# A change to a kernel

A Trainium2 kernel in raw Bass. Each change is traced through the code before it is run; then its result is given, and at the end why.

## The inputs

From the reference program:

~~~python
kernel_name = 'mk_conv_seq_d1_conv_nchw16_5d5294'
~~~

The reference program's inputs, by name, type and shape:

~~~text
x: float32 [16, 16, 197, 768]
L0_conv_down_w: float32 [192, 768]
L0_conv_down_b: float32 [192]
L0_conv_ldw_w: float32 [192, 1, 3, 3]
L0_conv_lpw_w: float32 [192, 192]
L0_conv_lnorm_g: float32 [192]
L0_conv_lnorm_b: float32 [192]
L0_conv_tdw_w: float32 [192, 1, 3]
L0_conv_tpw_w: float32 [192, 192]
L0_conv_tmlp_w1: float32 [384, 192]
L0_conv_tmlp_b1: float32 [384]
L0_conv_tmlp_w2: float32 [192, 384]
L0_conv_tmlp_b2: float32 [192]
L0_conv_tnorm_g: float32 [192]
L0_conv_tnorm_b: float32 [192]
L0_conv_attn_in_w: float32 [576, 192]
L0_conv_attn_in_b: float32 [576]
L0_conv_attn_out_w: float32 [192, 192]
L0_conv_attn_out_b: float32 [192]
L0_conv_aproj_w: float32 [192, 192]
L0_conv_aproj_b: float32 [192]
L0_conv_anorm_g: float32 [192]
L0_conv_anorm_b: float32 [192]
L0_conv_gate_w1: float32 [192, 384]
L0_conv_gate_b1: float32 [192]
L0_conv_gate_w2: float32 [576, 192]
L0_conv_gate_b2: float32 [576]
L0_conv_up_w: float32 [768, 192]
L0_conv_up_b: float32 [768]
L0_conv_cls_w: float32 [768, 192]
L0_conv_cls_b: float32 [768]
~~~

## The kernel

This version passes the check below. Parts that the changes do not touch are left out, as marked.

~~~python
from contextlib import ExitStack
import concourse.bass as bass
from concourse import mybir
F32 = mybir.dt.float32
U32 = mybir.dt.uint32
ACT = mybir.ActivationFunctionType
ALU = mybir.AluOpType
AX = mybir.AxisListType
B, T, SIDE, C, A = 16, 16, 14, 768, 192
HW = SIDE * SIDE
PT = 2 * HW
HA = A // 2
KC = C // 128
PAIRS = T // 2
NPAIR = B * PAIRS
HID = 2 * A
KH = HID // 128
TOPK, HEADS = 8, 4
DH = A // HEADS
NANC = T * TOPK
EPS = 1e-5
PITCH = SIDE + 1
FP = PITCH * PITCH
GUARD = PITCH + 1
# ... lines 25 to 49 left out
def after(engine, clip, step):
    steps = CHAIN[engine]
    return clip * len(steps) + (steps.index(step) + 1)
def build(nc, xp, xcls, wdown, w96, wsetup, wcls, w2, aout, v96, v48, v128, consts, out, outcls):
    ds = bass.ds
    with ExitStack() as ctx:
        def sb(name, shape, dt=F32):
            return ctx.enter_context(nc.sbuf_tensor(name, shape, dt))
        def sem(name):
            return ctx.enter_context(nc.semaphore(name))
        WD = sb("WD", [128, KC, A])
# ... lines 61 to 65 left out
        VH = sb("VH", [DH, 3, HEADS])
        VP = sb("VP", [128, KH + 2 * KC])
        CST = sb("CST", [128, 2, 128])
        ONES = sb("ONES", [HA, 128])
        EPSC = sb("EPSC", [HA, 1])
# ... lines 71 to 74 left out
        def vec(name):
            a, m = V96[name]
            return VA[:, a:a + m]
        LPW, UP, AIN = wt("lpw", A), wt("up", C), wt("attn_in", 3 * A)
        APR, GW1, GW2 = wt("aproj", A), wt("gate1", A), wt("gate2", 3 * A)
        LDW = vec("ldw").rearrange("p (h k) -> p h k", k=9)
        TDW = vec("tdw").rearrange("p (h k) -> p h k", k=3)
        IDENT, MASK = CST[:, 0, :], CST[:, 1, :]
        XA = sb("XA", [128, KC, PT])
        XC = sb("XC", [128, KC, PT])
        PH = sb("PH", [HA, 2, GUARD + 4 * FP + 2])
        DL = sb("DL", [HA, 2, T + 2, HW])
        NRM = sb("NRM", [HA, 4, PAIRS, PT])
        CV = sb("CV", [HA, 2, 2 * FP])
        TV = sb("TV", [HA, 2, PT])
# ... lines 90 to 95 stand in the diff
        RY = sb("RY", [HA, 2, PT])
        RT = sb("RT", [HA, 2, PT])
        FT = sb("FT", [HA, 2, PT])
        FU = sb("FU", [HA, 2, 2, PT])
        FS = sb("FS", [HA, 2, B * T])
        MX = sb("MX", [1, 2, TOPK])
# ... lines 102 to 108 stand in the diff
        VV = sb("VV", [NANC, A])
        S = sb("S", [NANC, HEADS, NANC])
        ST = sb("ST", [NANC, HEADS, NANC])
        SM = sb("SM", [NANC, 3, HEADS])
        OH = sb("OH", [DH, HEADS, NANC])
        A1 = sb("A1", [HA, 2, NANC])
        A2 = sb("A2", [HA, 2, NANC])
        XCN = sb("XCN", [HA, 2, NANC])
        ASQ = sb("ASQ", [HA, 2, NANC])
        AY = sb("AY", [HA, NANC])
        AT = sb("AT", [HA, NANC])
        Z = sb("Z", [HA, 2, NANC])
        GIN = sb("GIN", [HA, 4])
        GH = sb("GH", [HA, 2])
        GT = sb("GT", [HA, 6])
        GM = sb("GM", [HA, 2])
        GG = sb("GG", [HA, 6])
        GB = sb("GB", [HA, 6])
        GC = sb("GC", [HA, 2])
        PS = ctx.enter_context(nc.psum_tensor("PS", [128, 8, 512], F32))
# ... lines 129 to 134 left out
        xa_loaded = [sem(f"xa_loaded{h}") for h in range(2)]
        xc_loaded = [sem(f"xc_loaded{h}") for h in range(2)]
        stored = [sem(f"stored{h}") for h in range(2)]
# ... lines 138 to 143 stand in the diff
        topk_step = sem("topk_step")
        gathered = sem("gathered")
        conv_taps = sem("conv_taps")
        conv_gelu = sem("conv_gelu")
        tconv_taps = sem("tconv_taps")
        tconv_gelu = sem("tconv_gelu")
# ... lines 150 to 160 left out
        newton_a = sem("newton_a")
# ... lines 162 to 164 left out
        weighted = sem("weighted")
        fused = sem("fused")
        scattered = sem("scattered")
        up_done = sem("up_done")
        resid = sem("resid")
        chain_pe = sem("chain_pe")
        chain_act = sem("chain_act")
        chain_dve = sem("chain_dve")
# ... lines 173 to 183 left out
        def halves(bank, n=PT, p=HA):
            return PS[0:p, bank:bank + 2, 0:n]
        def ph_base(slot):
            return GUARD + slot * (2 * FP)
# ... lines 188 to 190 left out
        def frame2(tile, start):
            v = tile[:, :, ds(start, FP)]
            return v.rearrange("p h (r c) -> p h r c", c=PITCH)[:, :, 0:SIDE, 0:SIDE]
        def rows(tile, half, start):
            v = tile[:, half, ds(start, SPAN)]
            return v.rearrange("p (r c) -> p r c", c=PITCH)[:, :, 0:SIDE]
# ... lines 197 to 237 left out
        def _(pe):
            setup = XC[0:HA].rearrange("p k n -> p (k n)")
            TPW = setup[:, 0:2 * A].rearrange("p (h c) -> p h c", h=2)
# ... lines 241 to 243 left out
            for m in range(2):
                for h in range(2):
                    mm = nc.tensor.matmul(PS[0:HA, m, 0:HID], TPW[:, h, HA * m:HA * m + HA], W1T[:, h, :],
                                          start=(h == 0), stop=(h == 1))
                mm.then_inc(setup_pe, 1)
            b2 = vec("mlp_b2")
            for h in range(2):
                mm = nc.tensor.matmul(PS[0:HA, 2, 0:1], ONES[:, 0:HA], b2[:, h:h + 1], start=(h == 0), stop=(h == 1))
            mm.then_inc(setup_pe, 1)
            pe.sem_inc(xa_used, 2)
            for done in (w1_done, w2_done, stats_done):
# ... lines 255 to 263 stand in the diff
                        mm = nc.tensor.matmul(PS[0:HA, m, 0:PT], WD[:, k, HA * m:HA * m + HA], XA[:, k, :],
# ... lines 265 to 270 stand in the diff
                for m in range(2):
                    for h in range(2):
                        mm = nc.tensor.matmul(PS[0:HA, 2 + m, 0:PT], LPW[:, h, HA * m:HA * m + HA], GL[:, h, :],
                                              start=(h == 0), stop=(h == 1))
                mm.then_inc(lpw_done, 1)
            def salience(s):
# ... lines 277 to 288 stand in the diff
                    mm.then_inc(w1_done, 1)
            def transition(s):
                pe.wait_ge(local_out, s + 1)
                for k in range(KH):
                    pe.wait_ge(h_ready, KH * s + (KH + k + 1))
                    for m in range(2):
# ... lines 295 to 355 stand in the diff
                for m in range(2):
                    for q in range(4):
# ... lines 358 to 403 stand in the diff
            pe.wait_ge(cls_mean, 1)
            WC = XC[0:HA].rearrange("p k n -> p (k n)")[:, 0:2 * C].rearrange("p (h n) -> p h n", h=2)
            for m in range(KC):
                pe.wait_ge(resid, KC * NPAIR + 2)
                if m >= 2:
                    pe.wait_ge(cls_out, m - 1)
                for h in range(2):
                    mm = nc.tensor.matmul(PS[:, 4 + m % 2, 0:B * T], WC[:, h, 128 * m:128 * m + 128], FS[:, h, :],
                                          start=(h == 0), stop=(h == 1))
                mm.then_inc(cls_mm, 1)
        @block.scalar
        def _(act):
# ... lines 416 to 421 left out
            def take_ph(s, j):
                act.wait_ge(xa_used, 2 * s + 4)
                act.wait_ge(gathered, s)
                hold(act, delta_ready, 2 * s)
                for h in range(2):
                    nc.scalar.activation(window(PH, h, ph_base(j & 1)),
                                         PS[0:HA, h, 0:PT].rearrange("p (f r c) -> p f r c", f=2, c=SIDE),
                                         ACT.Identity, bias=vec("down_b")[:, h:h + 1]).then_inc(ph_ready, 1)
            def take_abs(s, b, j):
                act.wait_ge(delta_ready, 2 * s + 2)
                hold(act, abs_summed, s)
                for h in range(2):
                    nc.scalar.activation(AD[:, h, :], DL[:, h, ds(2 * j + 1, 2), :].rearrange("p f n -> p (f n)"), ACT.Abs,
                                         accum_out=DPS[:, h, b & 1, ds(j, 1)]).then_inc(abs_ready, 1)
            def take_local(s, j):
                act.wait_ge(lpw_done, s + 1)
                hold(act, fused, s + 1)
                nc.scalar.activation(NRM[:, 0:2, j, :], halves(2), ACT.Identity).then_inc(local_out, 1)
                act.wait_ge(local_out, s + 1)
                hold(act, sq_summed, 2 * s + 1)
                nc.scalar.activation(SQ[:], NRM[:, 0:2, j, :], ACT.Square).then_inc(sq_ready, 1)
            def gelus(s):
                act.wait_ge(tconv_taps, 6 * s + 6)
                nc.scalar.activation(TV[:], TV[:], ACT.Gelu).then_inc(tconv_gelu, 1)
                act.wait_ge(w2_done, s + 1)
                for m in range(KH):
                    act.wait_ge(w1_done, KH * s + (m + 2))
                    nc.scalar.activation(H1[:, m, :], PS[:, (0, 1, 6)[m], 0:PT], ACT.Gelu,
                                         bias=VP[:, m:m + 1]).then_inc(h_ready, 1)
            def take_transition(s, j):
                hold(act, w2_done, s + 2)
                for h in range(2):
                    nc.scalar.activation(NRM[:, 2 + h, j, :], PS[0:HA, 2 + h, 0:PT], ACT.Identity,
                                         bias=vec("mlp_b2")[:, h:h + 1]).then_inc(trans_out, 1)
# ... lines 456 to 458 left out
            def conv_gelus(s):
                act.wait_ge(conv_taps, 18 * s + 18)
                act.wait_ge(lpw_done, s)
                for h in range(2):
                    nc.scalar.activation(GL[:, h, :].rearrange("p (f r c) -> p f r c", f=2, c=SIDE),
                                         window(CV, h, 0), ACT.Gelu).then_inc(conv_gelu, 1)
            def rsqrts(s):
                act.wait_ge(stats_done, s + 2)
                act.wait_ge(normed, s + 1)
# ... lines 468 to 519 stand in the diff
            pool.memset(DL[:, :, 0, :], 0.0).then_inc(consts_set, 1)
            pool.memset(DL[:, :, T + 1, :], 0.0).then_inc(consts_set, 1)
            for done in (gathered, sq_summed, scattered):
                pool.sem_inc(done, 1)
            pool.wait_ge(consts_set, 4)
            def sum_abs(s):
                pool.wait_ge(abs_ready, 2 * s + 2)
                pool.wait_ge(sal_ready, s)
                nc.gpsimd.tensor_tensor(ADS[:], AD[:, 0, :], AD[:, 1, :], ALU.add).then_inc(abs_summed, 1)
            def sum_squares(s, n):
# ... lines 530 to 554 stand in the diff
            sum_abs(0)
            gather(0, 0, 0)
            with pool.Fori(1, PAIRS) as j:
# ... lines 558 to 561 left out
            with pool.Fori(1, B) as b:
# ... lines 563 to 580 left out
        def _(dve):
# ... lines 582 to 597 left out
            for h in range(2):
                v.tensor_scalar(LPW[:, h, :], LPW[:, h, :], WM[0:HA, h:h + 1], None, ALU.subtract)
            for k in range(KH):
                v.tensor_scalar(W2[:, k, :], W2[:, k, :], WM[:, 2 + k:3 + k], None, ALU.subtract).then_inc(setup_dve, 1)
            dve.wait_ge(setup_pe, 3)
            v.tensor_tensor(vec("mlp_b2"), vec("mlp_b2"), PS[0:HA, 2, 0:1].to_broadcast([HA, 2]), ALU.subtract).then_inc(setup_dve, 1)
            def delta(s, b, j):
                dve.wait_ge(ph_ready, 2 * s + 2)
                here = ph_base(j & 1)
                before = here if isinstance(j, int) and j == 0 else ph_base(1 - (j & 1)) + FP
# ... lines 608 to 613 stand in the diff
                for k in range(3):
                    for h in range(2):
                        src = DL[:, h, ds(2 * j + k, 2), :].rearrange("p f n -> p (f n)")
                        if k == 0:
                            tap = v.tensor_scalar(TV[:, h, :], src, TDW[:, h, 0:1], None, ALU.mult)
                        else:
                            dve.wait_ge(tconv_taps, 6 * s + (2 * k + h - 1))
# ... lines 621 to 636 stand in the diff
            def frame_sums(k):
                dve.wait_ge(scattered, k + 2)
                v.tensor_reduce(FS[:, :, ds(2 * k, 2)], FU[:, k & 1, :, :].rearrange("p h (f n) -> p h f n", f=2), AX.X, ALU.add)
            def residual(k, m):
                dve.wait_ge(up_done, KC * k + (m + 1 + 2 * KC))
                if m % HK == 0:
                    dve.wait_ge(xc_loaded[m // HK], 16 * k + 16)
                v.scalar_tensor_tensor(out=XC[:, m, :], in0=PS[:, 4 + m % 2, 0:PT], scalar=VP[:, KH + m:KH + m + 1],
                                       in1=XC[:, m, :], op0=ALU.add, op1=ALU.add).then_inc(resid, 1)
            def topk(s):
                hold(dve, sal_ready, s + 1)
                for f in range(2):
                    sal = PS[0:1, 7, f * HW:(f + 1) * HW]
                    v.max(MX[:, f, :], sal).then_inc(topk_step, 1)
                for f in range(2):
                    sal = PS[0:1, 7, f * HW:(f + 1) * HW]
                    hold(dve, topk_step, 5 * s + 2)
                    v.max_index(IDN[:, f * TOPK:(f + 1) * TOPK], MX[:, f, :], sal).then_inc(topk_step, 1)
                dve.wait_ge(topk_step, 5 * s + 4)
                v.tensor_copy(IDX[0:1, s & (2 * PAIRS - 1), :], IDN[:]).then_inc(topk_step, 1)
            def fuse(k, j):
                dve.wait_ge(up_done, KC * k + KC)
                for h in range(2):
                    v.tensor_scalar(FT[:, h, :], NRM[:, 2 + h, j, :], GG[:, 2 + h:3 + h], GC[:, h:h + 1],
                                    ALU.mult, ALU.add).then_inc(weighted, 1)
                for h in range(2):
                    dve.wait_ge(weighted, 2 * k + (h + 1))
                    last = v.scalar_tensor_tensor(out=FU[:, k & 1, h, :], in0=NRM[:, h, j, :], scalar=GG[:, h:h + 1],
                                                  in1=FT[:, h, :], op0=ALU.mult, op1=ALU.add)
                last.then_inc(fused, 1)
            def finalize(s, j):
                dve.wait_ge(rs_square, s + 1)
                v.scalar_tensor_tensor(out=RT[:], in0=halves(6), scalar=EPSC[:], in1=RT[:],
                                       op0=ALU.add, op1=ALU.mult).then_inc(newton_a, 1)
                dve.wait_ge(newton_a, s + 2)
                v.tensor_scalar(RT[:], RT[:], -0.5, 1.5, ALU.mult, ALU.add).then_inc(newton_b, 1)
                dve.wait_ge(newton_b, s + 1)
                v.tensor_tensor(RY[:], RY[:], RT[:], ALU.mult).then_inc(newton_c, 1)
                dve.wait_ge(newton_c, s + 1)
                for n in range(2):
# ... lines 677 to 793 stand in the diff
            for m in range(KC):
                dve.wait_ge(cls_mm, m + 1)
                v.scalar_tensor_tensor(out=XK[:, m, :], in0=PS[:, 4 + m % 2, 0:B * T],
                                       scalar=VP[:, KH + KC + m:KH + KC + m + 1], in1=XK[:, m, :],
                                       op0=ALU.add, op1=ALU.add).then_inc(cls_out, 1)
# ... lines 799 to 842 left out
~~~

## The check

Each version is built for the chip and then run in the instruction-level simulator with its race detector on. The run must end, and the outputs must be finite and agree with the reference within bounds. A version can fail by a data race, a semaphore race, a deadlock, NaN or inf, wrong values, a read of memory that it has not written, or a refusal by the build. The simulator fills memory that was never written with NaN and refuses most reads of bytes that still belong to an earlier tile.

## Change 1, to the kernel above

~~~diff
--- before.py
+++ after.py
@@ -90,6 +90,7 @@
         GL = sb("GL", [HA, 2, PT])
         H1 = sb("H1", [128, KH, PT])
         AD = sb("AD", [HA, 2, PT])
+        PD = sb("PD", [HA, 2, 2, PT])
         ADS = sb("ADS", [HA, PT])
         SQ = sb("SQ", [HA, 2, PT])
         SQS = sb("SQS", [HA, 2, PT])
@@ -102,7 +103,7 @@
         IDN = sb("IDN", [1, 2 * TOPK], U32)
         IDX = sb("IDX", [1, 2 * PAIRS, 2 * TOPK], U32)
         DPS = sb("DPS", [HA, 2, 2, PAIRS])
-        G = sb("G", [HA, 2, 4, NANC])
+        G = sb("G", [HA, 2, 2, NANC])
         TOK = sb("TOK", [HA, 2, NANC])
         QH = sb("QH", [DH, HEADS, NANC])
         KHD = sb("KHD", [DH, HEADS, NANC])
@@ -138,6 +139,7 @@
         xa_used = sem("xa_used")
         ph_ready = sem("ph_ready")
         delta_ready = sem("delta_ready")
+        ph_delta = sem("ph_delta")
         abs_ready = sem("abs_ready")
         abs_summed = sem("abs_summed")
         sal_ready = sem("sal_ready")
@@ -255,9 +257,10 @@
                 pe.sem_inc(done, 1)
             pe.wait_ge(setup_act, 1)
             pe.wait_ge(setup_dve, 7)
-            def down(s):
+            def down_start(s):
                 pe.wait_ge(h_ready, KH * s)
-                for k in range(KC):
+            def down_blocks(s, blocks):
+                for k in blocks:
                     if k % HK == 0:
                         pe.wait_ge(xa_loaded[k // HK], 16 * s + 16)
                     for m in range(2):
@@ -265,6 +268,9 @@
                                               start=(k == 0), stop=(k == KC - 1))
                     if k % HK == HK - 1:
                         mm.then_inc(xa_used, 1)
+            def down(s):
+                down_start(s)
+                down_blocks(s, range(KC))
             def local(s):
                 pe.wait_ge(conv_gelu, 2 * s + 2)
                 pe.wait_ge(trans_out, 2 * s + 1)
@@ -277,12 +283,13 @@
                 pe.wait_ge(abs_summed, s + 1)
                 pe.wait_ge(newton_a, s)
                 nc.tensor.matmul(PS[0:1, 7, 0:PT], ONES[:, 0:1], ADS[:], start=True, stop=True).then_inc(sal_ready, 1)
-            def hidden(s, with_a):
-                pe.wait_ge(tconv_gelu, s + 1)
-                if with_a:
-                    pe.wait_ge(ph_ready, 2 * s + 4)
-                pe.wait_ge(newton_a, s + 1)
-                for m in range(KH):
+            def hidden(s, blocks=range(KH), with_a=True):
+                if blocks[0] == 0:
+                    pe.wait_ge(tconv_gelu, s + 1)
+                    if with_a:
+                        pe.wait_ge(ph_ready, 2 * s + 4)
+                    pe.wait_ge(newton_a, s + 1)
+                for m in blocks:
                     for h in range(2):
                         mm = nc.tensor.matmul(PS[:, (0, 1, 6)[m], 0:PT], W1P[:, h, 128 * m:128 * m + 128], TV[:, h, :],
                                               start=(h == 0), stop=(h == 1))
@@ -295,61 +302,72 @@
                         mm = nc.tensor.matmul(PS[0:HA, 2 + m, 0:PT], W2[:, k, HA * m:HA * m + HA], H1[:, k, :],
                                               start=(k == 0), stop=(k == KH - 1))
                 mm.then_inc(w2_done, 1)
-            def stats(s, with_a):
+            def stats(s, with_a=True):
                 for n in range(2):
                     pe.wait_ge(sq_summed, 2 * s + (n + 2))
                     if n and with_a:
                         pe.wait_ge(topk_step, 5 * s + 10)
                     mm = nc.tensor.matmul(PS[0:HA, 6 + n, 0:PT], ONES[:, 0:HA], SQS[:, n, :], start=True, stop=True)
                 mm.then_inc(stats_done, 1)
-            def up(k):
+            def up_block(k, m):
+                pe.wait_ge(resid, KC * k + (m + 1))
+                for h in range(2):
+                    mm = nc.tensor.matmul(PS[:, 4 + m % 2, 0:PT], UP[:, h, 128 * m:128 * m + 128],
+                                          FU[:, k & 1, h, :], start=(h == 0), stop=(h == 1))
+                mm.then_inc(up_done, 1)
+            def up(k, s=None):
                 pe.wait_ge(scattered, k + 2)
                 for m in range(KC):
-                    pe.wait_ge(resid, KC * k + (m + 1))
-                    for h in range(2):
-                        mm = nc.tensor.matmul(PS[:, 4 + m % 2, 0:PT], UP[:, h, 128 * m:128 * m + 128],
-                                              FU[:, k & 1, h, :], start=(h == 0), stop=(h == 1))
-                    mm.then_inc(up_done, 1)
-            def chain(c):
+                    up_block(k, m)
+                    if s is not None and m == 1:
+                        salience(s)
+            def heads(c):
                 pe.wait_ge(resid, KC * PAIRS * c + 2)
                 pe.wait_ge(chain_dve, after("dve", c, "tok"))
                 for part in range(2):
                     for hd in range(HEADS):
                         col = part * A + hd * DH
                         for h in range(2):
-                            mm = nc.tensor.matmul(PS[0:DH, 4 + part, hd * NANC:(hd + 1) * NANC],
-                                                  AIN[:, h, col:col + DH], TOK[:, h, :], start=(h == 0), stop=(h == 1))
+                            mm = nc.tensor.matmul(PS[0:DH, 4 + part, hd * NANC:(hd + 1) * NANC], AIN[:, h, col:col + DH],
+                                                  TOK[:, h, :], start=(h == 0), stop=(h == 1))
                 mm.then_inc(chain_pe, 1)
+            def values(c):
                 pe.wait_ge(chain_dve, after("dve", c, "q"))
                 for h in range(2):
                     mm = nc.tensor.matmul(PS[:, 4, 0:A], TOK[:, h, :], AIN[:, h, 2 * A:3 * A], start=(h == 0), stop=(h == 1))
                 mm.then_inc(chain_pe, 1)
+            def scores(c):
                 pe.wait_ge(chain_dve, after("dve", c, "k"))
                 for hd in range(HEADS):
                     mm = nc.tensor.matmul(PS[:, 5, hd * NANC:(hd + 1) * NANC], QH[:, hd, :], KHD[:, hd, :], start=True, stop=True)
                 mm.then_inc(chain_pe, 1)
+            def turn(c):
                 pe.wait_ge(chain_act, after("act", c, "v"))
                 pe.wait_ge(chain_dve, after("dve", c, "prob"))
                 for hd in range(HEADS):
                     mm = nc.tensor.transpose(PS[:, 4, hd * NANC:(hd + 1) * NANC], S[:, hd, :], IDENT)
                 mm.then_inc(chain_pe, 1)
+            def mix(c):
                 pe.wait_ge(chain_dve, after("dve", c, "turned"))
                 for hd in range(HEADS):
                     mm = nc.tensor.matmul(PS[0:DH, 5, hd * NANC:(hd + 1) * NANC], VV[:, hd * DH:(hd + 1) * DH], ST[:, hd, :],
                                           start=True, stop=True)
                 mm.then_inc(chain_pe, 1)
+            def attn_out(c):
                 pe.wait_ge(chain_dve, after("dve", c, "mixed"))
                 for m in range(2):
                     for hd in range(HEADS):
                         mm = nc.tensor.matmul(PS[0:HA, 4, m * NANC:(m + 1) * NANC], AOUT[:, hd, HA * m:HA * m + HA],
                                               OH[:, hd, :], start=(hd == 0), stop=(hd == HEADS - 1))
                 mm.then_inc(chain_pe, 1)
+            def anchors(c):
                 pe.wait_ge(chain_dve, after("dve", c, "out"))
                 for m in range(2):
                     for h in range(2):
                         mm = nc.tensor.matmul(PS[0:HA, 5, m * NANC:(m + 1) * NANC], APR[:, h, HA * m:HA * m + HA],
                                               A1[:, h, :], start=(h == 0), stop=(h == 1))
                 mm.then_inc(chain_pe, 1)
+            def mean_gate1(c):
                 pe.wait_ge(chain_dve, after("dve", c, "ap_scaled"))
                 for h in range(2):
                     nc.tensor.matmul(PS[0:HA, 4, 0:NANC], ONES[:, 0:HA], A2[:, h, :], start=(h == 0), stop=(h == 1))
@@ -358,46 +376,78 @@
                         mm = nc.tensor.matmul(PS[0:HA, 4, 256 + m:257 + m], GW1[:, q, HA * m:HA * m + HA],
                                               GIN[:, q:q + 1], start=(q == 0), stop=(q == 3))
                 mm.then_inc(chain_pe, 1)
+            def anchor_var(c):
                 pe.wait_ge(chain_act, after("act", c, "square"))
                 for h in range(2):
                     mm = nc.tensor.matmul(PS[0:HA, 5, 0:NANC], ONES[:, 0:HA], ASQ[:, h, :], start=(h == 0), stop=(h == 1))
                 mm.then_inc(chain_pe, 1)
+            def gate2(c):
                 pe.wait_ge(chain_act, after("act", c, "gelu"))
                 for q in range(6):
                     for h in range(2):
                         mm = nc.tensor.matmul(PS[0:HA, 4, 300 + q:301 + q], GW2[:, h, HA * q:HA * q + HA], GH[:, h:h + 1],
                                               start=(h == 0), stop=(h == 1))
                 mm.then_inc(chain_pe, 1)
-            def back(s, with_a):
-                hidden(s, with_a)
-                transition(s)
-                stats(s, with_a)
             down(0)
             salience(0)
-            with pe.Fori(1, PAIRS) as j:
+            down(1)
+            local(0)
+            salience(1)
+            hidden(0)
+            transition(0)
+            with pe.Fori(2, PAIRS) as j:
                 down(j)
+                stats(j - 2)
                 local(j - 1)
                 salience(j)
-                back(j - 1, True)
+                hidden(j - 1)
+                transition(j - 1)
             with pe.Fori(1, B) as b:
-                s = b * PAIRS
-                down(s)
+                s, c = b * PAIRS, b - 1
+                heads(c)
+                down_start(s)
+                down_blocks(s, (0, 1))
+                values(c)
+                scores(c)
+                down_blocks(s, (2, 3, 4, 5))
+                turn(c)
+                stats(s - 2)
+                mix(c)
                 local(s - 1)
+                attn_out(c)
                 salience(s)
-                back(s - 1, True)
-                chain(b - 1)
+                hidden(s - 1, (0,))
+                anchors(c)
+                hidden(s - 1, (1, 2))
+                mean_gate1(c)
+                transition(s - 1)
+                anchor_var(c)
+                gate2(c)
                 with pe.Fori(1, PAIRS) as j:
                     s = b * PAIRS + j
                     down(s)
+                    stats(s - 2)
                     local(s - 1)
-                    up(s - (PAIRS + 1))
-                    salience(s)
-                    back(s - 1, True)
+                    up(s - (PAIRS + 1), s)
+                    hidden(s - 1)
+                    transition(s - 1)
                 up(b * PAIRS - 1)
-            s = NPAIR - 1
+            s, c = NPAIR - 1, B - 1
+            heads(c)
+            values(c)
+            scores(c)
+            stats(s - 1, False)
             local(s)
-            back(s, False)
-            chain(B - 1)
+            turn(c)
+            mix(c)
+            hidden(s, (0, 1, 2), False)
+            attn_out(c)
+            transition(s)
+            anchors(c)
+            mean_gate1(c)
+            stats(s, False)
+            anchor_var(c)
+            gate2(c)
             with pe.Fori(NPAIR - PAIRS, NPAIR) as k:
                 up(k)
             pe.wait_ge(cls_loaded, 32)
@@ -468,52 +518,79 @@
                 nc.scalar.activation(RY[:], halves(6), ACT.Abs_reciprocal_sqrt, bias=EPSC[:]).then_inc(rs_first, 1)
                 act.wait_ge(rs_first, s + 1)
                 nc.scalar.activation(RT[:], RY[:], ACT.Square).then_inc(rs_square, 1)
-            def chain(c):
+            def take_values(c):
                 act.wait_ge(chain_pe, after("pe", c, "v"))
                 nc.scalar.activation(VV[:], PS[:, 4, 0:A], ACT.Identity).then_inc(chain_act, 1)
+            def attn_exp(c):
                 act.wait_ge(chain_dve, after("dve", c, "shifted"))
                 nc.scalar.activation(S[:], S[:], ACT.Exp).then_inc(chain_act, 1)
+            def anchor_squares(c):
                 act.wait_ge(chain_dve, after("dve", c, "centred"))
                 nc.scalar.activation(ASQ[:], XCN[:], ACT.Square).then_inc(chain_act, 1)
+            def gate_gelu(c):
                 act.wait_ge(chain_dve, after("dve", c, "gate1"))
                 nc.scalar.activation(GH[:], GH[:], ACT.Gelu).then_inc(chain_act, 1)
+            def gate_exp(c):
                 act.wait_ge(chain_dve, after("dve", c, "gshift"))
                 nc.scalar.activation(GT[:], GT[:], ACT.Exp).then_inc(chain_act, 1)
+            def anchor_rsqrt(c):
                 act.wait_ge(chain_pe, after("pe", c, "var"))
                 nc.scalar.activation(AY[:], PS[0:HA, 5, 0:NANC], ACT.Abs_reciprocal_sqrt, bias=EPSC[:]).then_inc(chain_act, 1)
                 act.wait_ge(chain_act, after("act", c, "rsqrt"))
                 nc.scalar.activation(AT[:], AY[:], ACT.Square).then_inc(chain_act, 1)
-            def back(s, j):
-                take_local(s, j)
-                gelus(s)
-                take_transition(s, j)
             take_ph(0, 0)
             take_abs(0, 0, 0)
             conv_gelus(0)
-            with act.Fori(1, PAIRS) as j:
+            take_ph(1, 1)
+            take_abs(1, 0, 1)
+            take_local(0, 0)
+            gelus(0)
+            take_transition(0, 0)
+            conv_gelus(1)
+            with act.Fori(2, PAIRS) as j:
                 take_ph(j, j)
+                rsqrts(j - 2)
                 take_abs(j, 0, j)
-                back(j - 1, j - 1)
+                take_local(j - 1, j - 1)
+                gelus(j - 1)
+                take_transition(j - 1, j - 1)
                 conv_gelus(j)
-                rsqrts(j - 1)
             with act.Fori(1, B) as b:
-                s = b * PAIRS
+                s, c = b * PAIRS, b - 1
+                take_values(c)
+                attn_exp(c)
                 take_ph(s, 0)
+                rsqrts(s - 2)
                 take_abs(s, b, 0)
-                back(s - 1, PAIRS - 1)
+                take_local(s - 1, PAIRS - 1)
+                gelus(s - 1)
+                anchor_squares(c)
+                gate_gelu(c)
+                take_transition(s - 1, PAIRS - 1)
                 conv_gelus(s)
-                chain(b - 1)
-                rsqrts(s - 1)
+                gate_exp(c)
+                anchor_rsqrt(c)
                 with act.Fori(1, PAIRS) as j:
                     s = b * PAIRS + j
                     take_ph(s, j)
+                    rsqrts(s - 2)
                     take_abs(s, b, j)
-                    back(s - 1, j - 1)
+                    take_local(s - 1, j - 1)
+                    gelus(s - 1)
+                    take_transition(s - 1, j - 1)
                     conv_gelus(s)
-                    rsqrts(s - 1)
-            back(NPAIR - 1, PAIRS - 1)
-            chain(B - 1)
-            rsqrts(NPAIR - 1)
+            s, c = NPAIR - 1, B - 1
+            take_values(c)
+            attn_exp(c)
+            rsqrts(s - 1)
+            take_local(s, PAIRS - 1)
+            gelus(s)
+            take_transition(s, PAIRS - 1)
+            anchor_squares(c)
+            gate_gelu(c)
+            rsqrts(s)
+            gate_exp(c)
+            anchor_rsqrt(c)
         @block.gpsimd
         def _(pool):
             pool.memset(PH[:], 0.0).then_inc(consts_set, 1)
@@ -530,25 +607,22 @@
                 pool.wait_ge(sq_ready, 2 * s + (n + 1))
                 pool.wait_ge(stats_done, s + 1)
                 nc.gpsimd.tensor_tensor(SQS[:, n, :], SQ[:, 0, :], SQ[:, 1, :], ALU.add).then_inc(sq_summed, 1)
+            def tokens(k):
+                for f in range(2):
+                    yield f, nc.values_load_multi_w_load_instructions(
+                        IDX[0:1, k & (2 * PAIRS - 1), f * TOPK:(f + 1) * TOPK], engines=[pool.engine],
+                        min_val=0, max_val=HW - 1)[1]
             def gather(s, b, j):
                 pool.wait_ge(topk_step, 5 * s + 5)
-                for f in range(2):
-                    for r in range(TOPK):
-                        token = pool.value_load(IDX[0:1, s & (2 * PAIRS - 1), f * TOPK + r:f * TOPK + r + 1],
-                                                min_val=0, max_val=HW - 1)
-                        row = (token * 4682) >> 16
-                        col = (2 * j + f) * TOPK + r
-                        nc.gpsimd.tensor_copy(G[:, b & 1, 0:2, ds(col, 1)],
-                                              PH[:, :, ds(token + row + ((j & 1) * (2 * FP) + (GUARD + f * FP)), 1)])
-                        last = nc.gpsimd.tensor_copy(G[:, b & 1, 2:4, ds(col, 1)],
-                                                     DL[:].rearrange("p h f n -> p h (f n)")[:, :, ds(token + (2 * j + (f + 1)) * HW, 1)])
+                for f, frame in tokens(s):
+                    for r, token in enumerate(frame):
+                        last = nc.gpsimd.tensor_copy(G[:, b & 1, :, ds((2 * j + f) * TOPK + r, 1)],
+                                                     PD[:, s & 1, :, ds(token + f * HW, 1)])
                 last.then_inc(gathered, 1)
             def scatter(k, j):
                 pool.wait_ge(fused, k + (PAIRS + 1))
-                for f in range(2):
-                    for r in range(TOPK):
-                        token = pool.value_load(IDX[0:1, k & (2 * PAIRS - 1), f * TOPK + r:f * TOPK + r + 1],
-                                                min_val=0, max_val=HW - 1)
+                for f, frame in tokens(k):
+                    for r, token in enumerate(frame):
                         at = FU[:, k & 1, :, ds(token + f * HW, 1)]
                         last = nc.gpsimd.tensor_tensor(at, at, Z[:, :, ds((2 * j + f) * TOPK + r, 1)], ALU.add)
                 last.then_inc(scattered, 1)
@@ -608,6 +682,14 @@
                 for f, prev in ((0, before), (1, here)):
                     v.tensor_tensor(DL[:, :, ds(2 * j + 1 + f, 1), :].rearrange("p h f (r c) -> p h (f r) c", c=SIDE),
                                     frame2(PH, here + f * FP), frame2(PH, prev), ALU.subtract).then_inc(delta_ready, 1)
+            def anchor_source(s, j):
+                dve.wait_ge(gathered, s)
+                for f in range(2):
+                    dve.wait_ge(delta_ready, 2 * s + (f + 1))
+                    v.tensor_tensor(PD[:, s & 1, :, f * HW:(f + 1) * HW].rearrange("p h (r c) -> p h r c", c=SIDE),
+                                    frame2(PH, ph_base(j & 1) + f * FP),
+                                    DL[:, :, ds(2 * j + 1 + f, 1), :].rearrange("p h f (r c) -> p h (f r) c", c=SIDE),
+                                    ALU.add).then_inc(ph_delta, 1)
             def tconv(s, j, with_a=True):
                 dve.wait_ge(w1_done, KH * s + 1)
                 dve.wait_ge(delta_ready, 2 * s + (4 if with_a else 2))
@@ -621,16 +703,17 @@
                             tap = v.scalar_tensor_tensor(out=TV[:, h, :], in0=src, scalar=TDW[:, h, k:k + 1],
                                                          in1=TV[:, h, :], op0=ALU.mult, op1=ALU.add)
                         tap.then_inc(tconv_taps, 1)
-            def conv_tap(s, j, k):
-                off = (k // 3 - 1) * PITCH + (k % 3 - 1)
-                for h in range(2):
-                    src, dst = rows(PH, h, ph_base(j & 1) + off), rows(CV, h, 0)
+            def conv_taps_of(s, j, first, last):
+                for step in range(first, last):
+                    k, h = step // 2, step % 2
+                    src = rows(PH, h, ph_base(j & 1) + (k // 3 - 1) * PITCH + (k % 3 - 1))
+                    dst = rows(CV, h, 0)
                     if k == 0:
                         if h == 0:
                             dve.wait_ge(conv_gelu, 2 * s)
                         tap = v.tensor_scalar(dst, src, LDW[:, h, 0:1], None, ALU.mult)
                     else:
-                        dve.wait_ge(conv_taps, 18 * s + (2 * k + h - 1))
+                        dve.wait_ge(conv_taps, 18 * s + (step - 1))
                         tap = v.scalar_tensor_tensor(out=dst, in0=src, scalar=LDW[:, h, k:k + 1], in1=dst,
                                                      op0=ALU.mult, op1=ALU.add)
                     tap.then_inc(conv_taps, 1)
@@ -677,117 +760,158 @@
                     last = v.tensor_tensor(NRM[:, 2 * n:2 * n + 2, j, :], NRM[:, 2 * n:2 * n + 2, j, :],
                                            RY[:, n:n + 1, :].to_broadcast([HA, 2, PT]), ALU.mult)
                 last.then_inc(normed, 1)
-            def chain(c):
-                def done(instruction, step):
-                    instruction.then_inc(chain_dve, 1)
-                    dve.wait_ge(chain_dve, after("dve", c, step))
-                done(v.tensor_reduce(GIN[:, 0:2], DPS[:, :, c & 1, :], AX.X, ALU.add), "dp")
-                done(v.tensor_scalar(GIN[:, 0:2], GIN[:, 0:2], 1.0 / (T * HW), None, ALU.mult), "dp_scaled")
+            def link(instruction, c, step):
+                instruction.then_inc(chain_dve, 1)
+                dve.wait_ge(chain_dve, after("dve", c, step))
+            def clip_delta(c):
+                link(v.tensor_reduce(GIN[:, 0:2], DPS[:, :, c & 1, :], AX.X, ALU.add), c, "dp")
+                link(v.tensor_scalar(GIN[:, 0:2], GIN[:, 0:2], 1.0 / (T * HW), None, ALU.mult), c, "dp_scaled")
                 dve.wait_ge(gathered, PAIRS * c + (PAIRS + 1))
-                done(v.tensor_tensor(TOK[:], G[:, c & 1, 0:2, :], G[:, c & 1, 2:4, :], ALU.add), "tok")
+                link(v.tensor_copy(TOK[:], G[:, c & 1, :, :]), c, "tok")
+            def take_heads(c):
                 dve.wait_ge(chain_pe, after("pe", c, "qk"))
                 for part, dst, step in ((0, QH, "q"), (1, KHD, "k")):
-                    done(v.tensor_tensor(dst[:], PS[0:DH, 4 + part, 0:HEADS * NANC].rearrange("p (h n) -> p h n", h=HEADS),
-                                         VH[:, part, :].unsqueeze(2).to_broadcast([DH, HEADS, NANC]), ALU.add), step)
+                    link(v.tensor_tensor(dst[:], PS[0:DH, 4 + part, 0:HEADS * NANC].rearrange("p (h n) -> p h n", h=HEADS),
+                                         VH[:, part, :].unsqueeze(2).to_broadcast([DH, HEADS, NANC]), ALU.add), c, step)
+            def softmax_top(c):
                 dve.wait_ge(chain_pe, after("pe", c, "scores"))
-                done(v.scalar_tensor_tensor(out=S[:], in0=PS[:, 5, 0:HEADS * NANC].rearrange("p (h n) -> p h n", h=HEADS),
+                link(v.scalar_tensor_tensor(out=S[:], in0=PS[:, 5, 0:HEADS * NANC].rearrange("p (h n) -> p h n", h=HEADS),
                                             scalar=float(DH) ** -0.5,
                                             in1=MASK.unsqueeze(1).to_broadcast([NANC, HEADS, NANC]),
-                                            op0=ALU.mult, op1=ALU.add), "masked")
-                done(v.tensor_reduce(SM[:, 0, :], S[:], AX.X, ALU.max), "max")
-                done(v.tensor_tensor(S[:], S[:], SM[:, 0, :].unsqueeze(2).to_broadcast([NANC, HEADS, NANC]),
-                                     ALU.subtract), "shifted")
+                                            op0=ALU.mult, op1=ALU.add), c, "masked")
+                link(v.tensor_reduce(SM[:, 0, :], S[:], AX.X, ALU.max), c, "max")
+                link(v.tensor_tensor(S[:], S[:], SM[:, 0, :].unsqueeze(2).to_broadcast([NANC, HEADS, NANC]),
+                                     ALU.subtract), c, "shifted")
+            def softmax_end(c):
                 dve.wait_ge(chain_act, after("act", c, "exp"))
-                done(v.tensor_reduce(SM[:, 1, :], S[:], AX.X, ALU.add), "sum")
-                done(v.reciprocal(SM[:, 2, :], SM[:, 1, :]), "recip")
-                done(v.tensor_tensor(S[:], S[:], SM[:, 2, :].unsqueeze(2).to_broadcast([NANC, HEADS, NANC]),
-                                     ALU.mult), "prob")
+                link(v.tensor_reduce(SM[:, 1, :], S[:], AX.X, ALU.add), c, "sum")
+                link(v.reciprocal(SM[:, 2, :], SM[:, 1, :]), c, "recip")
+                link(v.tensor_tensor(S[:], S[:], SM[:, 2, :].unsqueeze(2).to_broadcast([NANC, HEADS, NANC]),
+                                     ALU.mult), c, "prob")
+            def take_turned(c):
                 dve.wait_ge(chain_pe, after("pe", c, "turned"))
-                done(v.tensor_copy(ST[:], PS[:, 4, 0:HEADS * NANC].rearrange("p (h n) -> p h n", h=HEADS)), "turned")
+                link(v.tensor_copy(ST[:], PS[:, 4, 0:HEADS * NANC].rearrange("p (h n) -> p h n", h=HEADS)), c, "turned")
+            def take_mixed(c):
                 dve.wait_ge(chain_pe, after("pe", c, "mixed"))
-                done(v.tensor_tensor(OH[:], PS[0:DH, 5, 0:HEADS * NANC].rearrange("p (h n) -> p h n", h=HEADS),
-                                     VH[:, 2, :].unsqueeze(2).to_broadcast([DH, HEADS, NANC]), ALU.add), "mixed")
-                for bank, dst, bias, step in ((4, A1, "out_b", "out"), (5, A2, "proj_b", "anchor")):
-                    dve.wait_ge(chain_pe, after("pe", c, step))
-                    done(v.tensor_tensor(dst[:], PS[0:HA, bank, 0:2 * NANC].rearrange("p (h n) -> p h n", h=2),
-                                         vec(bias).unsqueeze(2).to_broadcast([HA, 2, NANC]), ALU.add), step)
-                done(v.tensor_reduce(GIN[:, 2:4], A2[:], AX.X, ALU.add), "ap")
-                done(v.tensor_scalar(GIN[:, 2:4], GIN[:, 2:4], 1.0 / NANC, None, ALU.mult), "ap_scaled")
+                link(v.tensor_tensor(OH[:], PS[0:DH, 5, 0:HEADS * NANC].rearrange("p (h n) -> p h n", h=HEADS),
+                                     VH[:, 2, :].unsqueeze(2).to_broadcast([DH, HEADS, NANC]), ALU.add), c, "mixed")
+            def take_projected(c, bank, dst, bias, step):
+                dve.wait_ge(chain_pe, after("pe", c, step))
+                link(v.tensor_tensor(dst[:], PS[0:HA, bank, 0:2 * NANC].rearrange("p (h n) -> p h n", h=2),
+                                     vec(bias).unsqueeze(2).to_broadcast([HA, 2, NANC]), ALU.add), c, step)
+            def take_anchors(c):
+                take_projected(c, 5, A2, "proj_b", "anchor")
+                link(v.tensor_reduce(GIN[:, 2:4], A2[:], AX.X, ALU.add), c, "ap")
+                link(v.tensor_scalar(GIN[:, 2:4], GIN[:, 2:4], 1.0 / NANC, None, ALU.mult), c, "ap_scaled")
+            def centre(c):
                 dve.wait_ge(chain_pe, after("pe", c, "mean_gate1"))
-                done(v.tensor_tensor(XCN[:], A2[:], PS[0:HA, 4, 0:NANC].unsqueeze(1).to_broadcast([HA, 2, NANC]),
-                                     ALU.subtract), "centred")
-                done(v.tensor_tensor(GH[:], vec("gate_b1"), PS[0:HA, 4, 256:258], ALU.add), "gate1")
+                link(v.tensor_tensor(XCN[:], A2[:], PS[0:HA, 4, 0:NANC].unsqueeze(1).to_broadcast([HA, 2, NANC]),
+                                     ALU.subtract), c, "centred")
+                link(v.tensor_tensor(GH[:], vec("gate_b1"), PS[0:HA, 4, 256:258], ALU.add), c, "gate1")
+            three = [HA, 3, 2]
+            g3 = GT[:].rearrange("p (g h) -> p g h", h=2)
+            def gates_top(c):
                 dve.wait_ge(chain_pe, after("pe", c, "gate2"))
-                done(v.tensor_tensor(GT[:], vec("gate_b2"), PS[0:HA, 4, 300:306], ALU.add), "gate2")
-                done(v.tensor_tensor(GM[:], GT[:, 0:2], GT[:, 2:4], ALU.max), "gmax1")
-                done(v.tensor_tensor(GM[:], GM[:], GT[:, 4:6], ALU.max), "gmax2")
-                three = [HA, 3, 2]
-                g3 = GT[:].rearrange("p (g h) -> p g h", h=2)
-                done(v.tensor_tensor(g3, g3, GM[:].unsqueeze(1).to_broadcast(three), ALU.subtract), "gshift")
+                link(v.tensor_tensor(GT[:], vec("gate_b2"), PS[0:HA, 4, 300:306], ALU.add), c, "gate2")
+                link(v.tensor_tensor(GM[:], GT[:, 0:2], GT[:, 2:4], ALU.max), c, "gmax1")
+                link(v.tensor_tensor(GM[:], GM[:], GT[:, 4:6], ALU.max), c, "gmax2")
+                link(v.tensor_tensor(g3, g3, GM[:].unsqueeze(1).to_broadcast(three), ALU.subtract), c, "gshift")
+            def gates_end(c):
                 dve.wait_ge(chain_act, after("act", c, "gate_exp"))
-                done(v.tensor_tensor(GM[:], GT[:, 0:2], GT[:, 2:4], ALU.add), "gsum1")
-                done(v.tensor_tensor(GM[:], GM[:], GT[:, 4:6], ALU.add), "gsum2")
-                done(v.reciprocal(GM[:], GM[:]), "grecip")
-                done(v.tensor_tensor(g3, g3, GM[:].unsqueeze(1).to_broadcast(three), ALU.mult), "gates")
-                done(v.tensor_tensor(GG[:], GT[:], vec("gain"), ALU.mult), "gains")
-                done(v.tensor_tensor(GB[:], GT[:], vec("beta"), ALU.mult), "betas")
-                done(v.tensor_tensor(GC[:], GB[:, 0:2], GB[:, 2:4], ALU.add), "const1")
-                done(v.tensor_tensor(GC[:], GC[:], GB[:, 4:6], ALU.add), "const2")
+                link(v.tensor_tensor(GM[:], GT[:, 0:2], GT[:, 2:4], ALU.add), c, "gsum1")
+                link(v.tensor_tensor(GM[:], GM[:], GT[:, 4:6], ALU.add), c, "gsum2")
+                link(v.reciprocal(GM[:], GM[:]), c, "grecip")
+                link(v.tensor_tensor(g3, g3, GM[:].unsqueeze(1).to_broadcast(three), ALU.mult), c, "gates")
+                link(v.tensor_tensor(GG[:], GT[:], vec("gain"), ALU.mult), c, "gains")
+                link(v.tensor_tensor(GB[:], GT[:], vec("beta"), ALU.mult), c, "betas")
+                link(v.tensor_tensor(GC[:], GB[:, 0:2], GB[:, 2:4], ALU.add), c, "const1")
+                link(v.tensor_tensor(GC[:], GC[:], GB[:, 4:6], ALU.add), c, "const2")
+            def anchor_norm(c):
                 dve.wait_ge(chain_act, after("act", c, "rsqrt_sq"))
-                done(v.scalar_tensor_tensor(out=AT[:], in0=PS[0:HA, 5, 0:NANC], scalar=EPSC[:], in1=AT[:],
-                                            op0=ALU.add, op1=ALU.mult), "newton1")
-                done(v.tensor_scalar(AT[:], AT[:], -0.5, 1.5, ALU.mult, ALU.add), "newton2")
-                done(v.tensor_tensor(AY[:], AY[:], AT[:], ALU.mult), "newton3")
+                link(v.scalar_tensor_tensor(out=AT[:], in0=PS[0:HA, 5, 0:NANC], scalar=EPSC[:], in1=AT[:],
+                                            op0=ALU.add, op1=ALU.mult), c, "newton1")
+                link(v.tensor_scalar(AT[:], AT[:], -0.5, 1.5, ALU.mult, ALU.add), c, "newton2")
+                link(v.tensor_tensor(AY[:], AY[:], AT[:], ALU.mult), c, "newton3")
                 dve.wait_ge(scattered, PAIRS * c + 1)
-                done(v.tensor_tensor(Z[:], XCN[:], AY[:].unsqueeze(1).to_broadcast([HA, 2, NANC]), ALU.mult), "znorm")
-                done(v.tensor_tensor(Z[:], Z[:], GG[:, 4:6].unsqueeze(2).to_broadcast([HA, 2, NANC]), ALU.mult), "z")
-            def finish_and_conv(k, s, j):
+                link(v.tensor_tensor(Z[:], XCN[:], AY[:].unsqueeze(1).to_broadcast([HA, 2, NANC]), ALU.mult), c, "znorm")
+                link(v.tensor_tensor(Z[:], Z[:], GG[:, 4:6].unsqueeze(2).to_broadcast([HA, 2, NANC]), ALU.mult), c, "z")
+            def front(s, b, j):
+                delta(s, b, j)
+                anchor_source(s, j)
+            def finish(k):
                 frame_sums(k)
                 for m in range(KC):
                     residual(k, m)
-                    if s is not None:
-                        conv_tap(s, j, m)
-                if s is not None:
-                    for m in range(KC, 9):
-                        conv_tap(s, j, m)
-            delta(0, 0, 0)
+            front(0, 0, 0)
             topk(0)
-            for m in range(9):
-                conv_tap(0, 0, m)
-            with dve.Fori(1, PAIRS) as j:
-                delta(j, 0, j)
+            conv_taps_of(0, 0, 0, 18)
+            front(1, 0, 1)
+            tconv(0, 0)
+            topk(1)
+            conv_taps_of(1, 1, 0, 18)
+            with dve.Fori(2, PAIRS) as j:
+                front(j, 0, j)
                 tconv(j - 1, j - 1)
+                finalize(j - 2, j - 2)
                 topk(j)
-                for m in range(9):
-                    conv_tap(j, j, m)
-                finalize(j - 1, j - 1)
+                conv_taps_of(j, j, 0, 18)
             with dve.Fori(1, B) as b:
-                s = b * PAIRS
-                delta(s, b, 0)
+                s, c = b * PAIRS, b - 1
+                clip_delta(c)
+                take_heads(c)
+                softmax_top(c)
+                softmax_end(c)
+                take_turned(c)
+                front(s, b, 0)
+                take_mixed(c)
                 tconv(s - 1, PAIRS - 1)
+                take_projected(c, 4, A1, "out_b", "out")
+                finalize(s - 2, PAIRS - 2)
+                take_anchors(c)
                 topk(s)
-                for m in range(9):
-                    conv_tap(s, 0, m)
-                chain(b - 1)
+                centre(c)
+                conv_taps_of(s, 0, 0, 8)
+                gates_top(c)
+                conv_taps_of(s, 0, 8, 18)
+                gates_end(c)
+                anchor_norm(c)
                 fuse(s - PAIRS, 0)
-                finalize(s - 1, PAIRS - 1)
                 with dve.Fori(1, PAIRS) as j:
                     s = b * PAIRS + j
-                    delta(s, b, j)
+                    k = s - (PAIRS + 1)
+                    front(s, b, j)
                     tconv(s - 1, j - 1)
-                    finish_and_conv(s - (PAIRS + 1), s, j)
-                    topk(s)
+                    finalize(s - 2, (j + (PAIRS - 2)) & (PAIRS - 1))
+                    frame_sums(k)
+                    for m in range(KC):
+                        residual(k, m)
+                        conv_taps_of(s, j, m, m + 1)
+                        if m == 3:
+                            topk(s)
+                    conv_taps_of(s, j, KC, 18)
                     fuse(s - PAIRS, j)
-                    finalize(s - 1, j - 1)
-                finish_and_conv(b * PAIRS - 1, None, None)
-            tconv(NPAIR - 1, PAIRS - 1, False)
-            chain(B - 1)
+                finish(b * PAIRS - 1)
+            s, c = NPAIR - 1, B - 1
+            clip_delta(c)
+            take_heads(c)
+            softmax_top(c)
+            softmax_end(c)
+            finalize(s - 1, PAIRS - 2)
+            take_turned(c)
+            tconv(s, PAIRS - 1, False)
+            take_mixed(c)
+            take_projected(c, 4, A1, "out_b", "out")
+            take_anchors(c)
+            centre(c)
+            finalize(s, PAIRS - 1)
+            gates_top(c)
+            gates_end(c)
+            anchor_norm(c)
             fuse(NPAIR - PAIRS, 0)
-            finalize(NPAIR - 1, PAIRS - 1)
             with dve.Fori(1, PAIRS) as j:
                 fuse(NPAIR - PAIRS + j, j)
-                finish_and_conv(NPAIR - PAIRS - 1 + j, None, None)
-            finish_and_conv(NPAIR - 1, None, None)
+                finish(NPAIR - PAIRS - 1 + j)
+            finish(NPAIR - 1)
             v.tensor_scalar(FS[:], FS[:], 1.0 / HW, None, ALU.mult).then_inc(cls_mean, 1)
             XK = XA[:].rearrange("p k n -> p (k n)")[:, 0:KC * B * T].rearrange("p (k n) -> p k n", k=KC)
             dve.wait_ge(cls_loaded, 32)
~~~

### Trace

1. Hunks in diff order.
- New PD [HA,2,2,PT]; G shrinks from 4 to 2 planes.
- New semaphore ph_delta.
- PE: `down` splits into start and blocks, `hidden` into blocks; `salience(s)` moves inside `up`. The chain becomes ten functions, and stats runs one pair later (banks 6 and 7).
- ACT: the chain is split and rsqrts runs one pair later.
- Pool: `tokens` uses a multi-value load; gather reads PD instead of PH and DL.
- DVE: `anchor_source`, `conv_taps_of`, split chain, finalize one pair later, topk between residuals.

2. Space. Per partition in bytes: NRM 50176, DL 28224, XA+XC 18816, PH 7344, CV 3600, eight buffers of 3136 (TV, GL, AD, SQ, SQS, RY, RT, FT) 25088, H1 4704, ADS 1568, FU 6272, FS 2048. Subtotal 147840. Weights by visible uses (LPW 1536, UP 6144, AIN 4608, APR 1536, GW1 3072, GW2 4608, WD 4608, W1P 3072, W2 2304, AOUT 3072): 34560, giving 182400. CST+ONES 1536, VV 768, S+ST 4096, QH+KHD+OH 6144, TOK 1024, A1/A2/XCN/ASQ/Z 5120, AY+AT 1024, new G 2048, IDX 1024, PD 6272: 211456. Small tiles come to about 756, so about 212212. The Trainium skill's SBUF page gives about 208 KiB usable. It fits by a few hundred bytes. Some declarations (lines 61-65) are left out, so a residual risk stays.

3. PD slots. Does a write hit a slot still being read? `dve.wait_ge(gathered, s)`: gathered starts at 1 and gather(s-1) brings it to s+1, so the value s means gather(s-2) has finished with slot s&1. At s=0 and 1 the initial 1 suffices. At s=127 it waits for gather(125). Closed.

4. Who orders the PD write before gather? Nothing printed waits on ph_delta; gather waits only `topk_step, 5 * s + 5`. Both producers are on DVE, PD first, and the skill calls the DVE queue strict FIFO. Issue order alone is not completion, but topk(s) waits sal_ready(s), then its own topk_step values, before the IDX copy signals. A later DVE instruction's completion is already used as cover: in `fuse`, only `last.then_inc(fused, 1)` covers the h=0 half that Pool reads. The skill's DRAIN passage says the next op starts only once the pipe empties, with a warning for immediate same-engine reads; here many instructions and waits intervene. No race is shown.

5. The read of DL inside `anchor_source` directly follows its write. `dve.wait_ge(delta_ready, 2 * s + (f + 1))` covers frame f. PH is overwritten by take_ph(s+2), which waits gathered s+2, meaning gather(s), and delta_ready 2s+4. Both follow anchor_source(s) on DVE. Closed. Shapes are [HA,2,14,14] on all operands. The value PH+DL equals the former TOK sum, so `tensor_copy(TOK, G)` is right.

6. Banks 6 and 7 with late stats. At pair s, stats(s-2) writes them. Bank 6 was read by gelus(s-2): `down_start` waits h_ready 3s, which with initial 3 means gelus(s-2). Bank 7 held salience(s-1): the wait is 5(s-2)+10 = 5s, topk(s-1). Then salience(s) waits newton_a s, which (initial 1) is finalize(s-2)'s bank read; hidden(s-1) waits the same s. For s=2: topk 10, newton_a 2. Closed.

7. Epilogue: `stats(s - 1, False)` omits the topk wait. Can it overwrite bank 7 before topk(127)? `heads(15)` comes earlier on PE and waits for "tok", which DVE makes after gathered 129, hence after gather(127) and topk(127). Closed. stats(127) follows transition(127), so bank 6 is free, and hidden(127) waited newton_a 128, finalize(126).

8. Chain counts. CHAIN is left out and unchanged, so signal order must equal the old order. DVE: dp, dp_scaled, tok, q, k, masked through prob, turned, mixed, out, anchor, ap, ap_scaled, centred, gate1, gate2 through gshift, gsum1 through const2, newton1 through z: identical. PE: qk, v, scores, turned, mixed, out, anchor, mean_gate1, var, gate2: identical. ACT: v, exp, square, gelu, gate_exp, rsqrt, rsqrt_sq: identical.

9. Deadlock at b=1, s=8. heads, down blocks 0-1, values and scores feed ACT exp and softmax. After the remaining down blocks, ACT take_ph(8) can run and DVE take_turned follows `turn`. stats(6) needs sums whose ACT sources ran at pair 7. mix feeds take_mixed; tconv(7) needs hidden(6). attn_out precedes salience(8), and finalize(6) follows "out" on DVE, so newton_a reaches 8. hidden block 0 needs tconv_gelu from ACT after take_local(7), whose local(7) is earlier. anchors then feeds take_anchors; topk(8) has its salience. ACT finishes gelus after hidden 1-2; anchor_squares waits for centred, made from mean_gate1, issued before transition. anchor_var, gate2 and gates_top follow; conv_gelus(8) needs taps 8-17 after gates_top; gate_exp comes after it. No cycle.

10. Inner trip s=9, k=0: PE does up blocks 0 and 1, salience(9), then block 2 needing resid 3, which residual(0,0) supplies. DVE reaches topk after residual 3, so both advance. At s=127 finalize(125) uses index (7+6)&7 = 5, right; at j=1 it is 7. Outer trip uses 6 for 8b-2, right. The middle trip j=4 uses 2.

11. Conv taps: steps 0..5 interleave, then 6..17; waits `18 * s + (step - 1)` equal the old 2k+h-1. In the clip head 0..8 and 8..18 add to 18. Closed.

12. Prologue: down(1) overwrites banks 0-1 after salience(0), which follows take_abs(0) and so take_ph(0). hidden(0) waits ph_ready 4, take_ph(1). conv_gelus(1) waits lpw_done 1 from local(0). Pool's first loop trip (lines 558-561 left out) can do sum_squares(0) since stats_done is 1. Epilogue: sum_squares(127) needs stats_done 128, stats(126), issued earlier; its DVE finalize(126) precedes take_turned, whose turn follows stats. rsqrts(127) waits for stats(127) and gate_gelu, both reachable.

13. Late finalize against fuse: fuse(s-8) uses pairs finalized by s-6 or earlier; in the tail finalize(127) precedes every remaining fuse. take_local's fused s+1 still protects NRM. DPS for clip_delta is ordered by topk(s-1) through sal_ready, and gathered 8c+9 is gather(8c+7).

14. Token loading: `values_load_multi_w_load_instructions(...)[1]` loads eight indices after topk_step 5s+5; scatter at k reads row k&15, overwritten only by topk(k+16). G columns (2j+f)*8+r reach 127. Register use and the return form rest on an unseen builder; eight live values at a time is modest. FU with `k & 1` plus a token has the same index form as PD.

15. Weighing: no ordering or value fault was found. The riskiest access is Pool's read of PD, with ph_delta never waited on; `pool.wait_ge(topk_step, 5 * s + 5)` closes it through DVE's later completion. Remaining risks are the narrow SBUF margin and the new load call. The forecast is a pass.

Verdict before the run: it passes the check (chance of passing: 80 in 100).

### Result

The version failed with a data race.

~~~text
RaceCondition: Single-core race (core 0)
WRITE(FT) without proper synchronization with prior op READ(FT) which is DVE instruction #6775, but this WRITE is only synchronized with DVE instructions through #6774.
Prior Instruction I-5589 : DVE TensorScalarPtr wait:S[weighted]>=241 out=[dt.float32@FU_set:[[1568, 96], [1, 392]]] in=[dt.float32@NRM_set:[[12544, 96], [1, 392]], dt.float32@GG_set:[[6, 96], [1, 1]], dt.float32@FT_set:[[784, 96], [1, 392]]] op0=AluOpType.mult reverse0=False op1=AluOpType.add reverse1=False apply_transpose=False is_tensor_scalar_addr=False is_scalar_tensor_tensor=True is_tensor_tensor_scan=False negate_second_output=False 
Current Instruction I-5604 : DVE TensorScalarPtr out=[dt.float32@FT_set:[[784, 96], [1, 392]]] in=[dt.float32@NRM_set:R[DVE_tmp_5611][[12544, 96], [1, 392]], dt.float32@GG_set+2:[[6, 96], [1, 1]], dt.float32@GC_set:[[2, 96], [1, 1]]] op0=AluOpType.mult reverse0=False op1=AluOpType.add reverse1=False apply_transpose=False is_tensor_scalar_addr=False is_scalar_tensor_tensor=False is_tensor_tensor_scan=False negate_second_output=False  update:S[weighted]++1
~~~

## Why change 1 failed

Another version passed the same check. Against the failing version:

~~~diff
--- before.py
+++ after.py
@@ -739,6 +739,7 @@
                 v.tensor_copy(IDX[0:1, s & (2 * PAIRS - 1), :], IDN[:]).then_inc(topk_step, 1)
             def fuse(k, j):
                 dve.wait_ge(up_done, KC * k + KC)
+                dve.wait_ge(fused, k + PAIRS)
                 for h in range(2):
                     v.tensor_scalar(FT[:, h, :], NRM[:, 2 + h, j, :], GG[:, 2 + h:3 + h], GC[:, h:h + 1],
                                     ALU.mult, ALU.add).then_inc(weighted, 1)
~~~

The message names the pair. `wait:S[weighted]>=241` fits `2 * k + (h + 1)` at k=120, h=0, so I-5589 is the last read of FT half 0 in `fuse(NPAIR - PAIRS, 0)`. I-5604 is the `tensor_scalar` that rewrites that half, in the first trip of the tail loop, `fuse(NPAIR - PAIRS + j, j)`, k=121.

The only wait between the read and the rewrite that could cover FT is `dve.wait_ge(up_done, KC * k + KC)`, 732. `residual` shows that up_done starts 2*KC=12 ahead, so 732 means up(119) is complete. That rests on DVE work before fuse(120). The later wait weighted>=242 covers only the two `tensor_scalar` writes. Hence "only synchronized" through #6774, one short of #6775.

In the old tail `finalize(NPAIR - 1, PAIRS - 1)` stood between the two fuses, and its newton waits covered the earlier DVE reads. The change moved it before both.

The repair, `dve.wait_ge(fused, k + PAIRS)`, waits for 129. fused starts at 8 (`scatter` waits k+PAIRS+1), so 129 means fuse(120) has ended. This adds the missing order.

The deciding rule, that the checker wants synchronization even for a same-engine write after a read on DVE, comes from the message. The Trainium skill's VectorE page measures only read-after-write, which one intervening DVE op cures. Here the half 1 instruction intervenes in a strict FIFO, so a chip is likely unharmed (not run).

On a chip. Only the checker objects to this; by the code and the pages no harm to the result on a chip follows (not run).

The trace in hindsight. Step 13 went wrong: "in the tail finalize(127) precedes every remaining fuse". It noticed the moved call but tested only NRM. It did not ask which waits left with the call, nor look at FT, a single buffer reused by successive fuses. Setting the two `-`/`+` tails side by side shows `fuse(NPAIR - PAIRS, 0)` now directly followed by `fuse(NPAIR - PAIRS + j, j)`. Counting up_done at k=121 gives 732, which reaches only up(119).

Later tail trips do close. Fuse(122) waits 738, up(120), whose block 5 waits resid 726, that is residual(120, 3), a DVE instruction after fuse(121). Only the first trip is open.

Step 4 treated completion of a later DVE instruction as cover, which holds where such a completion is waited on. At this place none is. Step 15's "No ordering or value fault was found" inherited the gap. The sums and counts of the other steps recount correctly.

To carry over. When a call is moved out from between two uses of one single-buffered tile on the same engine, count whether the remaining waits still reach the last read of the first use. Do this separately for the first trip of a tail loop.
